# A change to a kernel

A Trainium2 kernel in raw Bass. Each change is traced through the code before it is run; then its result is given, and at the end why.

## The inputs

From the reference program:

~~~python
kernel_name = 'mk_pixart_seq_d4_seqx_r8_194ec7'
~~~

The reference program's inputs, by name, type and shape:

~~~text
x: float32 [4, 512, 128]
cond_1024: float32 [4, 128]
ctx_1024: float32 [4, 77, 128]
mask_BxS2_bf1: bool [4, 77]
mask_SxS_bk0: bool [512, 512]
L0_xcond_adaLN_W: float32 [128, 1152]
L0_xcond_adaLN_b: float32 [1152]
L0_xcond_norm1_w: float32 [128]
L0_xcond_qkv_W: float32 [128, 384]
L0_xcond_attn_out_W: float32 [128, 128]
L0_xcond_normc_w: float32 [128]
L0_xcond_cq_W: float32 [128, 128]
L0_xcond_ck_W: float32 [128, 128]
L0_xcond_cv_W: float32 [128, 128]
L0_xcond_co_W: float32 [128, 128]
L0_xcond_norm2_w: float32 [128]
L0_xcond_mlp_W1: float32 [128, 512]
L0_xcond_mlp_b1: float32 [512]
L0_xcond_mlp_W2: float32 [512, 128]
L0_xcond_mlp_b2: float32 [128]
L1_xcond_ln_gamma: float32 [128]
L1_xcond_ln_beta: float32 [128]
L1_xcond_Wq: float32 [128, 128]
L1_xcond_Wk: float32 [128, 128]
L1_xcond_Wv: float32 [128, 128]
L1_xcond_router_W: float32 [384, 3]
L1_xcond_router_b: float32 [3]
L1_xcond_e_w1: float32 [3, 384, 256]
L1_xcond_e_b1: float32 [3, 256]
L1_xcond_e_w2: float32 [3, 256, 128]
L1_xcond_e_b2: float32 [3, 128]
L1_xcond_gate_w1: float32 [384, 128]
L1_xcond_gate_b1: float32 [128]
L1_xcond_gate_w2: float32 [128, 128]
L1_xcond_gate_b2: float32 [128]
L1_xcond_out_w: float32 [128, 128]
L1_xcond_out_b: float32 [128]
L2_xcond_Wq: float32 [128, 128]
L2_xcond_bq: float32 [128]
L2_xcond_Wkv: float32 [128, 256]
L2_xcond_bkv: float32 [256]
L2_xcond_Wp: float32 [128, 128]
L2_xcond_bp: float32 [128]
L2_xcond_Wss_q: float32 [128, 256]
L2_xcond_bss_q: float32 [256]
L2_xcond_Wss_kv: float32 [128, 256]
L2_xcond_bss_kv: float32 [256]
L3_xcond_W_mod: float32 [128, 768]
L3_xcond_b_mod: float32 [768]
L3_xcond_W_qkv: float32 [128, 384]
L3_xcond_b_qkv: float32 [384]
L3_xcond_W_proj: float32 [128, 128]
L3_xcond_b_proj: float32 [128]
L3_xcond_W_qc: float32 [128, 128]
L3_xcond_b_qc: float32 [128]
L3_xcond_W_kvc: float32 [128, 256]
L3_xcond_b_kvc: float32 [256]
L3_xcond_W_cproj: float32 [128, 128]
L3_xcond_b_cproj: float32 [128]
L3_xcond_W_mlp1: float32 [128, 512]
L3_xcond_b_mlp1: float32 [512]
L3_xcond_W_mlp2: float32 [512, 128]
L3_xcond_b_mlp2: float32 [128]
~~~

## The kernel

This version passes the check below. Parts that the changes do not touch are left out, as marked.

~~~python
from contextlib import ExitStack
import numpy as np
import concourse.bass as bass
from concourse import mybir
F32 = mybir.dt.float32
BF16 = mybir.dt.bfloat16
U8 = mybir.dt.uint8
ALU = mybir.AluOpType
ACT = mybir.ActivationFunctionType
AX = mybir.AxisListType
P = 128
B, T, D = 4, 512, 128
LANES = 2
H, HD = 16, 8
NK = 77
TB = T // P
G = H // 2
HG = 4
E, RH = 3, 256
# ... lines 20 to 26 left out
BIG = 1e30
# ... lines 28 to 33 left out
NMOD = 19
NLN = 9
GATES = (2, 5, 8, 15, 18)
SETUP_W = (("w_ada", 9 * D), ("w_ssq", 2 * D), ("w_sskv", 2 * D), ("w_mod", 6 * D), ("w_out", D),
           ("w_anchor", 7 * D), ("w_e2", 2 * E * D))
EARLY_W = (("cols", 32), ("mod_b", NMOD), ("e_b2", E), ("ident", P), ("tail", 2), ("w_rt", 3 * E), ("w_qkv0", 3 * D),
           ("w_o0", D), ("w_co", D), ("w_p2", D), ("w_pr3", D), ("w_cp3", D), ("w_ck", D), ("w_k1", D),
           ("w_cv", D), ("w_v1", D), ("w_kv2", 2 * D), ("w_kvc3", 2 * D))
# ... lines 42 to 51 stand in the diff
    "ln_stats": ("dve",), "ln_rstd": ("pool",), "ln_norm": ("dve",), "ln_t": ("pe", "act"),
# ... lines 53 to 92 left out
def of(s, *steps):
    return [(s, *step) for step in steps]
def using(resource, items):
    return [("take", resource)] + items + [("give", resource)]
def attention_end(s, a):
    return of(s, ("heads_t", a, 0), ("heads_t", a, 1), ("attn_t", a), ("attn_out", a))
def norm(s, n):
    return of(s, ("ln_stats", n), ("ln_rstd", n), ("ln_norm", n), ("ln_t", n))
# ... lines 101 to 106 left out
def stack_keys(s, a, half):
    return [("take", f"keys{half}")] + of(s, ("stack", a, 1, half))
# ... lines 109 to 115 stand in the diff
        return steps + (keys + rest if s == 0 else rest + keys)
# ... lines 117 to 119 left out
    core = attention(s, a)
# ... lines 121 to 123 left out
def mlp(s, m, n):
# ... lines 125 to 141 stand in the diff
         "proj": (.9, .5), "bias": (1.2,), "mlp_h": (.9, .6), "mlp_out": (3.5, 1.3), "l1_scores": (.8, .6), "l1_exp": (1.2,),
         "l1_probs": (.6,), "l1_probs_t": (.4, .5), "l1_evidence": (.9, .5), "router": (2., .5), "router_exp": (.1,),
         "router_probs": (.5,), "gate_h": (1.7, .6), "expert_h": (1.7, .6), "gate": (1.7, .5), "expert_out": (2., 1.),
# ... lines 145 to 150 stand in the diff
        self.steps, self.waiting = [], []
        self.free = dict.fromkeys(ENGINES, 0.)
        self.at = [dict() for _ in range(LANES)]
# ... lines 154 to 160 left out
    def ready(self, item):
        at, kind = self.at[item[0] % LANES], item[1]
        if kind == "max":
            return max(at.get("stacked", 0.), self.banks["max"][0])
        if kind == "exp":
            return max(at.get(("rows", item[3]), 0.), self.banks["exp"][0])
        if kind in ("max_parts", "max_t", "max_rows"):
            return at.get("maxima", 0.)
        if kind == "stack":
            return at.get("written", 0.)
        return at.get("chain", 0.)
    def run(self, item):
        self.steps.append(item)
        at, kind = self.at[item[0] % LANES], item[1]
        now = self.ready(item)
        for engine, hold in zip(STEPS[kind], self.holds(item)):
# ... lines 177 to 190 left out
            at["tiles"] = now
        elif kind not in ("pv", "ctx_out", "ctx_stack", "bias"):
            at["chain"] = max(now, at.get("chain", 0.))
    def product(self):
        while self.waiting:
            s, _, a, hg, k = step = self.waiting.pop()
            self.free["pe"] = max(self.free["pe"], self.at[s % LANES]["tiles"])
            self.run(step)
            if k == tiles(a) // 4 - 1 and hg % 2:
                at = self.at[s % LANES]
                at["chain"] = max(at["chain"], self.free["pe"] + LINK)
                self.run((s, "pv_out", a, hg // 2))
    def merge(self, lists):
        taken = {}
        def start(lane):
            item = lists[lane][0]
# ... lines 207 to 213 stand in the diff
            if not lanes:
                raise RuntimeError("each sequence waits for the other")
            lane = min(lanes, key=start)
            item = lists[lane].pop(0)
# ... lines 218 to 221 left out
            elif item[0] == "product":
                self.product()
                self.waiting.append(item[1])
# ... lines 225 to 227 left out
            else:
                if item[1] == "heads_t" and self.waiting and self.waiting[0][0] == item[0]:
                    self.product()
# ... lines 231 to 237 stand in the diff
    for e_ in STEPS[step_[1]]:
# ... lines 239 to 244 left out
MAX_STEPS, EXP_STEPS, PV_STEPS = all_of("max"), all_of("exp"), all_of("pv")
# ... lines 246 to 249 left out
def before_in_plan(step, s, *kinds):
    found = None
    for other in PLAN:
        if other == step:
            return found
        if other[1] in kinds and (s is None or s % LANES == other[0] % LANES):
            found = other
def freed_by(step):
    kind, engine = CHAIN[step[1]]
    return engine, (step[0], kind, *step[2:])
def build(nc, io, out):
    ctx = ExitStack()
    with ctx:
# ... lines 263 to 266 left out
        def sem(name):
            return ctx.enter_context(nc.semaphore(name))
        def per(name, shape, dt=F32):
            return [sb(f"{name}{lane}", shape, dt) for lane in range(LANES)] * (B // LANES)
# ... lines 271 to 286 left out
        cols, mod_b, e_b2, ident, tail = w("cols"), w("mod_b"), w("e_b2"), w("ident"), w("tail")
        w_rt = w("w_rt").rearrange("p (c e) -> p c e", c=3)
        w_qkv0, w_o0, w_co, w_p2, w_pr3, w_cp3 = w("w_qkv0"), w("w_o0"), w("w_co"), w("w_p2"), w("w_pr3"), w("w_cp3")
# ... lines 290 to 297 left out
        identb = sb("identb", [P, P], BF16); ones = sb("ones", [P, P])
        mod = sb("mod", [P, NMOD, B]); cond = sb("cond", [P, 2, B]); affine = sb("affine", [P, NLN, 2, B])
        anchors = sb("anchors", [P, 7, B]); rt_all = sb("rt_all", [P, B, E])
        g2_row = sb("g2_row", [1, D]); e2_row = sb("e2_row", [1, E * D])
        bias_b = sb("bias_b", [P, 5, D])
        mask_q = sb("mask_q", [P, TB, T], BF16); mask_k = sb("mask_k", [P, TB, T], BF16)
        eps_pow = sb("eps_pow", [P, 1])
        x = per("x", [P, TB, D])
        stats = per("stats", [P, TB, 6]); mv = per("mv", [P, TB, 2]); var = per("var", [P, TB]); rstd = per("rstd", [P, TB])
        cx = per("cx", [NK, D]); cstats = per("cstats", [NK, 6]); cmv = per("cmv", [NK, 2])
# ... lines 308 to 314 stand in the diff
        ksc = per("ksc", [P, 3, G, 2, NK], BF16); vac = per("vac", [NK, 3, 2, 2, 4, 32]); vc1 = per("vc1", [NK, D])
        qs = per("qs", [P, G, T], BF16); va = per("va", [P, 2, TB, 2, 4, 32])
# ... lines 317 to 327 left out
        xt = per("xt", [P, T]); aot = xt
        ro2 = [xt[s][:, :].rearrange("p (t d) -> p t d", t=TB) for s in range(B)]
        ks = shared("ks", [P, 2, G, T], BF16)
        hid = shared("hid", [P, 2 * E, T])
        qf, r1, r2 = ([[hid[s][:, 2 * i + w, :] for s in range(B)] for w in range(2)] for i in range(3))
        cb = [hid[s][:, 4:6, :].rearrange("p a n -> p (a n)")[:, 0:5 * P].rearrange("p (g m) -> p g m", g=5) for s in range(B)]
        qp = [per("qp", [P, 3, T], BF16),
              [u[s][:, :, :].rearrange("p a n -> p (a n)")[:, 0:3 * T // 2].bitcast(BF16).rearrange("p (c n) -> p c n", c=3) for s in range(B)]]
        evt = shared("evt", [P, T])
# ... lines 337 to 339 left out
        cxt = [pg[s][:, 0:3 * NK].rearrange("p (c n) -> p c n", c=3) for s in range(B)]
        kcr = [pg[s][:, 3 * NK:6 * NK].rearrange("p (c n) -> p c n", c=3) for s in range(B)]
        pr = sb("pr", [P, NSLOT * 4, T])
        scratch = pr[:, :, :].rearrange("p a n -> p (a n)")
        sw = columns(SETUP_W)
        def setup_w(name):
            at, n = column(SETUP_W, name)
            return scratch[:, at:at + n]
        w_ada, w_ssq, w_sskv, w_mod, w_out = (setup_w(n) for n in ("w_ada", "w_ssq", "w_sskv", "w_mod", "w_out"))
        w_anchor = setup_w("w_anchor").rearrange("p (c d) -> p c d", c=7)
# ... lines 350 to 359 stand in the diff
        exb = [ps(f"exb{n}", [P, T]) for n in range(2)]
# ... lines 361 to 367 stand in the diff
        dve_link, pool_link = sem("dve_link"), sem("pool_link")
        x_in = [sem(f"x_in{s}") for s in range(B)]; ctx_in = [sem(f"ctx_in{s}") for s in range(B)]
        cwrit = [sem(f"ctx_parts_written{s}") for s in range(B)]; cread = [sem(f"ctx_stacked{s}") for s in range(B)]
        qwrit = [sem(f"q_parts_written{s}") for s in range(B)]; kwrit = [sem(f"k_parts_written{s}") for s in range(B)]
        qread = [sem(f"q_stacked{s}") for s in range(B)]; kread = [[sem(f"k_stacked{s}_{h}") for h in range(2)] for s in range(B)]
        mrows = [sem(f"max_rows{s}") for s in range(B)]; stored = [sem(f"stored{s}") for s in range(B)]
        def link(eng, s, count, ins):
            ins.then_inc(s, 1)
# ... lines 376 to 399 stand in the diff
                def do(ins):
                    link(dve, dve_link, n, ins)
                dve.memset(ones[:, :], 1.0)
# ... lines 403 to 420 stand in the diff
                dve.tensor_copy(rv[:, :, 1, :], wv[:, :, 0, :])
                for e in range(2):
                    dve.tensor_copy(ks[0][:, e, :, :].rearrange("p g n -> p (g n)"), tail[:, e:e + 1].to_broadcast([P, G * T]))
                    for s in range(LANES):
                        dve.tensor_copy(ksc[s][:, :, :, e, :].rearrange("p l g n -> p (l g) n"),
                                        tail[:, e:e + 1].rearrange("p (a b) -> p a b", a=1).to_broadcast([P, 3 * G, NK]))
# ... lines 427 to 435 stand in the diff
                        dve.tensor_scalar(affine[:, n_, 0, :], affine[:, n_, 0, :], cols[:, C_NW + n_:C_NW + n_ + 1], None, ALU.mult)
                    else:
                        dve.tensor_scalar(affine[:, n_, 0, :], mod[:, sc, :], 1.0, None, ALU.add)
                    dve.tensor_copy(affine[:, n_, 1, :], mod[:, sh, :])
# ... lines 440 to 494 stand in the diff
        with nc.Block(no_gpsimd_drain=True) as block:
            def count(engine, step):
                return ORDER[engine][step]
            def chain_bank(pe, step):
                n = CHAIN_AT[step]
                if n >= 2:
                    engine, taken = freed_by(CHAIN_STEPS[n - 2])
                    pe.wait_ge(done[engine], count(engine, taken))
                return chain[n % 2]
            def bank(step):
                return chain[CHAIN_AT[step] % 2]
            def blocks(ap, n=TB):
                return ap.rearrange("p (t d) -> p t d", t=n)
# ... lines 508 to 512 left out
            def _(sp):
# ... lines 514 to 520 stand in the diff
                    sp.wait_ge(dve_done, count("dve", (s, "ctx_split")))
                    o = c_parts[s].rearrange("l p c n -> p l c n")
                    sp.dma_start(o[:, :, 0:3, :], kcp[s][:, :, :, :]).then_inc(cwrit[s], 16)
                    sp.dma_start(o[:, :, 3:5, :], kcp[s][:, :, 0:2, :]).then_inc(cwrit[s], 16)
                    sp.dma_start(o[:, :, 5, :], kcp[s][:, :, 0, :]).then_inc(cwrit[s], 16)
                def ctx_stack(k, s):
                    sp.wait_ge(cwrit[s], 48)
# ... lines 528 to 543 left out
                def stack(k, s, a, w, half=0):
                    if w == 0:
                        sp.wait_ge(qwrit[s], 48 * (a + 1))
                        sp.dma_start(qs[s][0:STACK, :, :],
                                     q_parts[s].rearrange("(g ed) c n -> (ed c) g n", g=G)).then_inc(qread[s], 16)
                    else:
                        sp.wait_ge(kwrit[s], 48 * (SELF.index(a) + 1))
                        n = CORES.index((s, a))
                        if n:
                            o, oa = CORES[n - 1]
                            sp.wait_ge(pe_done, count("pe", (o, "exp", oa, 2 * half + 1, 15)))
                        v = k_parts[s].rearrange("(g e d) c n -> e (d c) g n", e=2, d=HD)
                        for e in range(2):
                            sp.dma_start(ks[s][48 * e:48 * e + 48, e, 4 * half:4 * half + 4, :],
                                         v[e][:, 4 * half:4 * half + 4]).then_inc(kread[s][half], 16)
# ... lines 559 to 572 left out
            def _(pool):
                n = [0]
                def ctx_norm(k, s):
                    pool.wait_ge(dve_done, count("dve", (s, "ctx_stats")))
                    pool.wait_ge(pe_done, count("pe", (s, "ln_t", 0)))
                    link(pool, pool_link, n, pool.tensor_tensor(crstd[s][:, :], cvar[s][:, :], eps_pow[0:NK, 0:1].to_broadcast([NK, 2]), ALU.pow))
                    for j in range(2):
                        ins = pool.tensor_scalar(cxn[s][:, j, :], cx[s][:, :], cmv[s][:, 0:1], crstd[s][:, j:j + 1], ALU.subtract, ALU.mult)
                    ins.then_inc(pool_done, 1)
                def ln_rstd(k, s, m):
                    pool.wait_ge(dve_done, count("dve", (s, "ln_stats", m)))
                    pool.tensor_tensor(rstd[s][:, :], var[s][:, :], eps_pow[:, 0:1].to_broadcast([P, TB]), ALU.pow).then_inc(pool_done, 1)
                def bias(k, s, m):
                    b = {2: bias_b[:, 0:1, :], 3: g_bias[s][:, 1:2, :], 4: bias_b[:, 2:3, :],
                         5: g_bias[s][:, 0:1, :], 6: g_bias[s][:, 2:3, :]}[m]
                    if m in (3, 5, 6):
                        pool.wait_ge(dve_done, count("dve", (s, "gates", 0 if m == 5 else 1)))
                    pool.wait_ge(dve_done, count("dve", (s, "ln_norm", {2: 4, 3: 5, 4: 6, 5: 2, 6: 7}[m])))
                    pool.tensor_tensor(x[s][:, :, :], x[s][:, :, :], b.to_broadcast([P, TB, D]), ALU.add).then_inc(pool_done, 1)
                parts = locals()
                for step in PLAN:
                    if "pool" in STEPS[step[1]]:
                        parts[step[1]](step, step[0], *step[2:])
            @block.scalar
            def _(act):
                def ctx_t(k, s):
# ... lines 599 to 605 stand in the diff
                        ins = act.activation(dst[par], src[:, :, par, :, :], ACT.Identity)
# ... lines 607 to 619 left out
                def v(k, s, a):
                    act.wait_ge(pe_done, count("pe", k))
                    ins = heads_values([va[s][:, par, :, :, :, 16 * par:16 * par + 8].rearrange("p t h j d -> p (t h) j d") for par in range(2)],
                                       bank(k)[:, :].rearrange("p (th q j d) -> p th q j d", q=2, j=4, d=HD))
# ... lines 624 to 631 stand in the diff
                        act.wait_ge(dve_done, count("dve", reader))
                def proj(k, s, a, w):
# ... lines 634 to 638 left out
                    act.activation(qf[w][s][:, :], bank(k)[:, :], ACT.Identity, **kw).then_inc(act_done, 1)
# ... lines 640 to 665 left out
                def l1_probs_t(k, s):
                    act.wait_ge(pe_done, count("pe", k))
                    act.activation(pt[s][:, :], bank(k)[0:NK, :], ACT.Identity).then_inc(act_done, 1)
                def l1_evidence(k, s):
                    for o in range(B):
                        if PLAN.index((o, "ctx_out")) < PLAN.index(k):
                            act.wait_ge(cwrit[o], 48)
                    act.wait_ge(pe_done, count("pe", k))
                    act.activation(evt[s][:, :], bank(k)[:, :], ACT.Identity).then_inc(act_done, 1)
                def router_exp(k, s):
                    act.wait_ge(dve_done, count("dve", (s, "router")))
# ... lines 677 to 687 stand in the diff
                def mlp_h(k, s, m, c):
# ... lines 689 to 691 left out
                    act.activation(hid[s][:, c, :], bank(k)[:, :], ACT.Gelu_apprx_tanh,
                                   bias=cols[:, C_M1[m] + c:C_M1[m] + c + 1]).then_inc(act_done, 1)
# ... lines 694 to 698 left out
            def _(dve):
# ... lines 700 to 719 stand in the diff
                    if l == 0:
# ... lines 721 to 724 left out
                    else:
                        dve.tensor_tensor(g_pr[s][:, :], w_pr3[:, :], c[:, 0:D], ALU.mult)
# ... lines 727 to 732 stand in the diff
                    do(dve.bn_aggr(cmv[s][:, :], cstats[s][:, :]))
# ... lines 734 to 738 left out
                    dve.tensor_copy(ksc[s][96:97, 0, :, :, :].rearrange("p g e n -> p (g e) n"),
                                    cbias[s][96:97, :].rearrange("p (a n) -> p a n", a=1).to_broadcast([1, 2 * G, NK])).then_inc(dve_done, 1)
                def ctx_k(k, s):
# ... lines 742 to 745 left out
                    dve.tensor_scalar(kc[s][:, 1, :], c[:, 2, :], cols[:, C_K2:C_K2 + 1], None, ALU.add)
# ... lines 747 to 754 stand in the diff
                    dve.tensor_tensor(kcp[s][:, :, 2, :], kcr[s][:, :, :], kcp[s][:, :, 1, :], ALU.subtract).then_inc(dve_done, 1)
                def ln_stats(k, s, m):
                    if m == 0:
                        dve.wait_ge(x_in[s], 16)
# ... lines 759 to 794 left out
                def max(k, s, a, hg, t):
                    dve.wait_ge(pe_done, count("pe", k))
                    b = mxb[MAX_AT[k] % 2]
                    dst = mx[s][:, hg % 2]
                    if a in SELF:
                        g, e, qb = t // 8, t // 4 % 2, t % 4
                        if a == 0:
                            dve.tensor_tensor_reduce(b[:, :], b[:, :], mask_q[:, qb, :], 1.0, -3e38, ALU.add, ALU.max,
                                                     dst[:, qb, g, e:e + 1]).then_inc(dve_done, 1)
                        else:
                            dve.tensor_reduce(dst[:, qb, g, e:e + 1], b[:, :], AX.X, ALU.max).then_inc(dve_done, 1)
                    else:
                        dve.tensor_reduce(dst[:, t, :, :].rearrange("p g e -> p (g e)"),
                                          b[:, 0:4 * NK].rearrange("p (h n) -> p h n", h=4), AX.X, ALU.max).then_inc(dve_done, 1)
# ... lines 809 to 843 left out
                def l1_scores(k, s):
                    dve.wait_ge(pe_done, count("pe", k))
                    do(dve.tensor_reduce(m1[s][:, :], bank(k)[:, 0:TB * NK].rearrange("p (t n) -> p t n", t=TB), AX.X, ALU.max))
                    dve.tensor_scalar(nm1[s][:, :], m1[s][:, :], -SCALE1, None, ALU.mult).then_inc(dve_done, 1)
                def l1_probs(k, s):
                    dve.wait_ge(act_done, count("act", (s, "l1_exp")))
                    do(dve.reciprocal(rs1[s][:, :], s1[s][:, :]))
                    dve.tensor_tensor(es[s][:, :, :], es[s][:, :, :],
                                      rs1[s][:, :].rearrange("p (t a) -> p t a", a=1).to_broadcast([P, TB, NK]), ALU.mult).then_inc(dve_done, 1)
                def over_e(ap):
                    return ap.rearrange("p (t a) -> p t a", a=1).to_broadcast([P, TB, E])
# ... lines 855 to 861 stand in the diff
                    dve.wait_ge(act_done, count("act", (s, "router_exp")))
                    do(dve.tensor_reduce(lsum[s][:, :], lex[s][:, :, :], AX.X, ALU.add))
                    do(dve.reciprocal(lrec[s][:, :], lsum[s][:, :]))
                    dve.tensor_tensor(prob[s][:, :, :], lex[s][:, :, :], over_e(lrec[s][:, :]), ALU.mult).then_inc(dve_done, 1)
# ... lines 866 to 872 left out
                def l1_add(k, s):
# ... lines 874 to 876 left out
                    dve.scalar_tensor_tensor(x[s][:, :, :], ro2[s][:, :, :], 0.5, x[s][:, :, :], ALU.mult, ALU.add).then_inc(dve_done, 1)
                parts_ = locals()
                for step in PLAN:
                    if "dve" in STEPS[step[1]]:
# ... lines 881 to 886 stand in the diff
                    for i, g in enumerate(((0, 1, 2), (3, 4))[l]):
                        ins = pe.matmul(b[:, i * D:(i + 1) * D], cb[s][:, g, :], ident[:, :], start=True, stop=True)
                    ins.then_inc(pe_done, 1)
                def ctx_t(k, s):
                    b = chain_bank(pe, k)
                    pe.wait_ge(pool_done, count("pool", (s, "ctx_norm")))
                    for j in range(3):
                        src = cx[s][:, :] if j == 0 else cxn[s][:, j - 1, :]
# ... lines 895 to 932 left out
                def max(k, s, a, hg, t):
                    if (hg, t) == (0, 0):
                        pe.wait_ge(qread[s], 16 * (a + 1))
                        if a in SELF:
                            pe.wait_ge(kread[s][0], 32 * (SELF.index(a) + 1))
                        elif a == 1:
                            pe.wait_ge(cread[s], 96)
                    if (hg, t) == (2, 0) and a in SELF:
                        pe.wait_ge(kread[s][1], 32 * (SELF.index(a) + 1))
                    n = MAX_AT[k]
                    if n >= 2:
                        pe.wait_ge(dve_done, count("dve", MAX_STEPS[n - 2]))
                    b = mxb[n % 2]
                    R = MASKROW + 1
                    if a in SELF:
                        g, e, qb = 2 * hg + t // 8, t // 4 % 2, t % 4
                        ins = pe.matmul(b[:, :], qs[s][0:R, g, qb * P:(qb + 1) * P], ks[s][0:R, e, g, :], start=True, stop=True)
                    else:
                        for g in range(2):
                            ins = pe.matmul(b[:, g * 2 * NK:(g + 1) * 2 * NK], qs[s][0:R, 2 * hg + g, t * P:(t + 1) * P],
                                            ksc[s][0:R, CL[a], 2 * hg + g, :, :].rearrange("p e n -> p (e n)"), start=True, stop=True)
                    ins.then_inc(pe_done, 1)
                def max_t(k, s, a, hg):
# ... lines 956 to 958 left out
                        ins = pe.transpose(b[0:12, t * P:(t + 1) * P], mp[s][:, hg % 2, t].rearrange("p g c e -> p (g c e)"), identb[:, :])
# ... lines 960 to 965 stand in the diff
                        pe.wait_ge(act_done, count("act", EXP_STEPS[n - 2]))
                    b = exb[n % 2]
                    j, kb = t % 4, t // 4
# ... lines 969 to 1079 left out
def layout(inputs):
    a = {name: np.asarray(v) for name, v in inputs.items()}
    L0, L1, L2, L3 = (lambda name, l=l: a[f"L{l}_xcond_{name}"] for l in range(4))
# ... lines 1083 to 1091 left out
    cols = np.zeros((P, 32), np.float32)
# ... lines 1093 to 1115 left out
    def rotation(f):
# ... lines 1117 to 1123 stand in the diff
    return {name: np.ascontiguousarray(v) for name, v in arrays.items()}
def kernel(**inputs):
# ... lines 1126 to 1128 left out
    arrays = layout(inputs)
    io = {name: nc.dram_tensor(name, v.shape, mybir.dt.from_np(v.dtype), kind="ExternalInput").ap() for name, v in arrays.items()}
# ... lines 1131 to 1134 left out
~~~

## The check

Each version is built for the chip and then run in the instruction-level simulator with its race detector on. The run must end, and the outputs must be finite and agree with the reference within bounds. A version can fail by a data race, a semaphore race, a deadlock, NaN or inf, wrong values, a read of memory that it has not written, or a refusal by the build. The simulator fills memory that was never written with NaN and refuses most reads of bytes that still belong to an earlier tile.

## Change 1, to the kernel above

~~~diff
--- before.py
+++ after.py
@@ -42,10 +42,11 @@
 LATE_W = (("w_cq", D), ("w_m10", FC * P), ("w_m20", FC * D), ("w_q1", D), ("w_e1", 2 * E * RH), ("w_g1", 2 * D),
           ("w_g2", D), ("w_q2", D), ("w_qkv3", 3 * D), ("w_qc3", D), ("w_m11", FC * P), ("w_m21", FC * D))
 C_NW, C_GB, C_M1, C_E1, C_G1, C_Q2, C_K2, C_V2, C_QKV3, C_QC, C_KVC = 0, 3, (5, 9), 13, 19, 20, 21, 22, 23, 26, 27
-R_M2, R_P2, R_PR3, R_CP3, R_OUT, R_G2, NROW = (0, 1), 2, 3, 4, 5, 6, 7
+R_P2, R_PR3, R_CP3, R_OUT, NROW = 0, 1, 2, 3, 4
 ENGINES = ("pe", "act", "dve", "pool", "sp")
 STEPS = {
-    "load": ("sp",), "select": ("dve",), "gate_cols": ("dve",), "ctx_stats": ("dve",), "ctx_norm": ("pool",),
+    "mask_t": ("pe", "dve"), "bias_rows": ("pe", "dve"), "anchors_": ("pe", "dve"), "e2_t": ("pe", "dve"), "e2_out": ("pe", "dve"),
+    "load": ("sp",), "gate_cols": ("dve",), "ctx_stats": ("dve",), "ctx_norm": ("pool",),
     "gates": ("pe", "dve"),
     "ctx_t": ("pe", "act"), "ctx_k": ("pe", "dve"), "ctx_v": ("pe", "act"), "ctx_split": ("dve",),
     "ctx_out": ("sp",), "ctx_stack": ("sp",),
@@ -109,7 +110,7 @@
 def self_in(s, a, n):
     if a == 0:
         q, k = (of(s, ("rope", w, 0), ("rope", w, 1)) for w in range(2))
-        steps = (of(s, ("load",), ("select",)) + norm(s, n) + of(s, ("ctx_stats",))
+        steps = (of(s, ("load",)) + norm(s, n) + of(s, ("ctx_stats",))
                  + using("hidden", q + split(s, a, 0) + k + of(s, ("stack", a, 0)) + split(s, a, 1)))
         keys = stack_keys(s, a, 0) + stack_keys(s, a, 1)
         rest = of(s, ("v", a)) + conditioning(s)
@@ -125,17 +126,21 @@
     return norm(s, n) + of(s, ("bias", 5 + m)) + using("hidden", [("bunch", of(s, *[("mlp_h", m, c) for c in range(FC)]))]
                                                        + of(s, ("mlp_out", m)))
 def layer1(s):
-    return (norm(s, 3) + using("hidden", of(s, ("proj", 5, 0), ("l1_scores",)))
-            + using("gates", of(s, ("l1_exp",), ("l1_probs",), ("l1_probs_t",), ("l1_evidence",),
+    return (norm(s, 3) + using("hidden", of(s, ("proj", 5, 0)) + [("bunch", of(s, ("l1_scores",), ("l1_exp",)))])
+            + using("gates", of(s, ("l1_probs",), ("l1_probs_t",), ("l1_evidence",),
                                 ("router",), ("router_exp",), ("router_probs",))
                     + using("hidden", [("bunch", of(s, ("gate_h",), *[("expert_h", i) for i in range(2 * E)]))]
                             + of(s, ("gate",), *[("expert_out", t) for t in range(TB)])))
             + of(s, ("l1_add",)))
+def tables():
+    return using("tiles", using("gates", of(1, *[("mask_t", kb) for kb in range(TB)], ("bias_rows",), ("anchors_",),
+                                            ("e2_t", 0), ("e2_t", 1), ("e2_out", 0), ("e2_out", 1), ("e2_out", 2))))
 def sequence(s):
     return (self_in(s, 0, 0) + attention(s, 0) + attention_end(s, 0) + cross(s, 1, 1) + mlp(s, 0, 2) + layer1(s)
             + cross(s, 2, 4) + self_in(s, 3, 5) + attention(s, 3) + attention_end(s, 3) + cross(s, 4, 6) + mlp(s, 1, 7)
             + of(s, ("store",)))
-HOLDS = {"select": (.4,), "ln_stats": (1.4,), "ln_rstd": (1.,), "ln_norm": (1.,), "ctx_stats": (2.,), "ln_t": (.8, .7),
+HOLDS = {"mask_t": (.3, .7), "bias_rows": (1.2, .5), "anchors_": (3., .2), "e2_t": (.6, .5), "e2_out": (.9, .5),
+         "ln_stats": (1.4,), "ln_rstd": (1.,), "ln_norm": (1.,), "ctx_stats": (2.,), "ln_t": (.8, .7),
          "ctx_norm": (2.7,), "rope": (.9, 1.), "part1": (.5,), "parts": (1.8,), "v": (.9, .5), "ctx_t": (.2, .5),
          "ctx_k": (.8, .8), "gate_cols": (.7,), "ctx_v": (.9, .8), "gates": (.5, .8), "ctx_split": (1.6,), "max_parts": (.7,),
          "max_t": (.2, .3), "pv": (.9,), "pv_out": (.5,), "heads_t": (.4, .8), "attn_t": (.4, .5), "attn_out": (.9, .6),
@@ -145,6 +150,7 @@
          "l1_add": (1.3,), "load": (1.4,), "store": (.5,), "part1_out": (.5,), "parts_out": (.9,), "stack": (.9,),
          "ctx_out": (1.4,), "ctx_stack": (2.7,), "max_rows": (.9,)}
 LINK, LANDED = .5, 2.
+FAIR = .015
 AHEAD = .5
 class Order:
     def __init__(self):
@@ -207,7 +213,7 @@
             if item[0] in ("take", "give", "product"):
                 return 0.
             step = item[1][0] if item[0] == "bunch" else item
-            at = max(self.free[STEPS[step[1]][0]], self.ready(step))
+            at = max(self.free[STEPS[step[1]][0]], self.ready(step)) - FAIR * len(lists[lane])
             return at - (0. if step[1] in ("max", "exp") else AHEAD)
         while any(lists):
             lanes = [lane for lane in range(LANES) if lists[lane] and not (lists[lane][0][0] == "take" and lists[lane][0][1] in taken)]
@@ -231,7 +237,9 @@
                 self.run(item)
         return self.steps
 def plan():
-    return Order().merge([[item for s in range(lane, B, LANES) for item in sequence(s)] for lane in range(LANES)])
+    lists = [[item for s in range(lane, B, LANES) for item in sequence(s)] for lane in range(LANES)]
+    lists[1] = tables() + lists[1]
+    return Order().merge(lists)
 PLAN = plan()
 ORDER = {e: {} for e in ENGINES}
 for step_ in PLAN:
@@ -308,7 +316,6 @@
         cvar = per("cvar", [NK, 2]); crstd = per("crstd", [NK, 2])
         cmask = per("cmask", [P, NK], U8); cmaskf = per("cmaskf", [P, NK]); cany = per("cany", [P, 1])
         cbias = per("cbias", [P, NK], BF16)
-        aff = per("aff", [P, NLN, 2]); anc = per("anc", [P, 7]); rt_b = per("rt_b", [P, E]); gcol = per("gcol", [P, 5])
         g_o0 = per("g_o0", [P, D]); g_co = per("g_co", [P, D]); g_pr = per("g_pr", [P, D])
         g_mlp = per("g_mlp", [P, 2, D]); g_bias = per("g_bias", [P, 3, D])
         kc1 = per("kc1", [P, NK])
@@ -350,10 +357,10 @@
         w_e2 = setup_w("w_e2").rearrange("p (n d) -> p n d", n=2 * E)
         w_e2t = scratch[:, sw:sw + 2 * E * P].rearrange("p (e r) -> p e r", e=2 * E)
         mask_u = scratch[:, sw + 2 * E * P:sw + 2 * E * P + T].bitcast(U8).rearrange("p (t k) -> p t k", t=TB)
-        rows = hid[0][0:1, 0:2, :].rearrange("p a n -> p (a n)")[:, 0:NROW * D].rearrange("p (r d) -> p r d", r=NROW)
-        bvb = hid[0][:, 2, 0:3 * P].rearrange("p (a m) -> p a m", a=3)
-        cb_all = hid[0][:, 3, :].rearrange("p (b m) -> p b m", b=B)
-        rt_row = hid[0][0:1, 4, 0:E]
+        cb_all = scratch[:, sw + 2 * E * P:sw + 2 * E * P + B * P].rearrange("p (b m) -> p b m", b=B)
+        bvb = scratch[:, sw + 2 * E * P + T:sw + 2 * E * P + T + 3 * P].rearrange("p (a m) -> p a m", a=3)
+        rows = evt[0][0:1, :].rearrange("p (r d) -> p r d", r=NROW)
+        rt_row = scratch[0:1, sw + 2 * E * P + T + 3 * P:sw + 2 * E * P + T + 3 * P + E]
         chain = [ps(f"chain{n}", [P, T]) for n in range(2)]
         pvb = [ps(f"pvb{lane}", [P, T]) for lane in range(LANES)] * (B // LANES)
         mxb = [ps(f"mxb{n}", [P, T]) for n in range(2)]
@@ -361,7 +368,7 @@
         q_parts = [nc.dram_tensor(f"q_parts{lane}", [P, COMBOS, T], BF16).ap() for lane in range(LANES)] * (B // LANES)
         k_parts = [nc.dram_tensor(f"k_parts{lane}", [P, COMBOS, T], BF16).ap() for lane in range(LANES)] * (B // LANES)
         c_parts = [nc.dram_tensor(f"c_parts{lane}", [3, P, COMBOS, NK], BF16).ap() for lane in range(LANES)] * (B // LANES)
-        loaded, loaded_mask, loaded_late = sem("loaded"), sem("loaded_mask"), sem("loaded_late")
+        loaded, loaded_cond, loaded_mask, loaded_late = sem("loaded"), sem("loaded_cond"), sem("loaded_mask"), sem("loaded_late")
         set_pe, set_act, set_dve = sem("set_pe"), sem("set_act"), sem("set_dve")
         done = {e: sem(f"{e}_done") for e in ENGINES if e != "sp"}
         pe_done, act_done, dve_done, pool_done = (done[e] for e in ENGINES[:4])
@@ -376,24 +383,32 @@
             count[0] += 1
             eng.wait_ge(s, count[0])
         with nc.Block() as block:
-            LOADS = 16 * 7
+            LOADS = 16 * 8
             @block.sync
             def _(sp):
                 sp.dma_start(scratch[:, 0:sw], io["setup_w"]).then_inc(loaded, 16)
                 sp.dma_start(early[:, :], io["early_w"]).then_inc(loaded, 16)
+                for s in range(LANES):
+                    sp.dma_start(x[s][:, :, :], io["x"][s:s + 1].rearrange("a (t p) d -> p (a t) d", p=P)).then_inc(x_in[s], 16)
+                sp.dma_start(bias_b[:, 3:5, :], io["mlp_bias"].rearrange("(a r) d -> a r d", a=1).to_broadcast([P, 2, D])).then_inc(loaded, 16)
+                sp.dma_start(g2_row[0:1, :], io["gate_bias"]).then_inc(loaded, 16)
+                sp.dma_start(rows[0:1, :, :], io["bias_rows"].rearrange("(a r) d -> a r d", a=1)).then_inc(loaded, 16)
+                sp.dma_start(rt_row[0:1, :], io["L1_xcond_router_b"].rearrange("(a e) -> a e", a=1)).then_inc(loaded, 16)
                 sp.dma_start(late[:, :], io["late_w"]).then_inc(loaded_late, 16)
             @block.scalar
             def _(act):
-                act.dma_start(cond[:, 0, :], io["cond_t"]).then_inc(loaded, 16)
+                act.dma_start(cond[:, 0, :], io["cond_t"]).then_inc(loaded_cond, 16)
                 act.dma_start(mask_u[:, :, :], io["mask_SxS_bk0"].rearrange("(a p) k -> p a k", p=P)).then_inc(loaded_mask, 16)
                 act.dma_start(cos[:, :], io["c_cos"]).then_inc(loaded, 16)
                 act.dma_start(sin[:, :], io["c_sin"]).then_inc(loaded, 16)
-                act.dma_start(rows[0:1, :, :], io["bias_rows"].rearrange("(a r) d -> a r d", a=1)).then_inc(loaded, 16)
-                act.dma_start(rt_row[0:1, :], io["L1_xcond_router_b"].rearrange("(a e) -> a e", a=1)).then_inc(loaded, 16)
-                act.wait_ge(loaded, LOADS)
+                act.wait_ge(loaded_cond, 16)
                 act.activation(cond[:, 1, :], cond[:, 0, :], ACT.Silu).then_inc(set_act, 1)
             MODW = ([(w_ada, c, 0) for c in range(9)] + [(w_ssq, c, 1) for c in range(2)]
                     + [(w_sskv, c, 1) for c in range(2)] + [(w_mod, c, 1) for c in range(6)])
+            @block.gpsimd
+            def _(pool):
+                for s in range(LANES):
+                    pool.memset(qs[s][96:128, :, :], 1.0)
             @block.vector
             def _(dve):
                 n = [0]
@@ -403,18 +418,18 @@
                 dve.memset(eps_pow[:, :], -0.5)
                 for s in range(LANES):
                     dve.memset(va[s][:, :, :, :, :, :], 0.0)
-                    dve.memset(vac[s][:, :, :, :, :, :], 0.0)
-                    do(dve.memset(qs[s][96:128, :, :], 1.0))
+                    do(dve.memset(vac[s][:, :, :, :, :, :], 0.0))
                     for par in range(2):
                         dve.memset(va[s][:, par, :, :, :, 16 * par + 8:16 * par + 16], 1.0)
                         dve.memset(vac[s][:, :, par, :, :, 16 * par + 8:16 * par + 16], 1.0)
                 dve.wait_ge(loaded_mask, 16)
-                dve.tensor_scalar(mask_q[:, :, :], mask_u[:, :, :], 1.0, BIG, ALU.subtract, ALU.mult)
+                do(dve.tensor_scalar(mask_q[:, :, :], mask_u[:, :, :], 1.0, BIG, ALU.subtract, ALU.mult))
+                dve.wait_ge(loaded_cond, 16)
+                dve.tensor_copy(cb_all[:, :, :], cond[:, 0, :].rearrange("p (b a) -> p b a", a=1).to_broadcast([P, B, P]))
                 dve.wait_ge(loaded, LOADS)
-                dve.tensor_copy(identb[:, :], ident[:, :])
                 for i, c in enumerate((C_V2, C_QKV3 + 2, C_KVC + 1)):
                     dve.tensor_copy(bvb[:, i, :], cols[:, c:c + 1].to_broadcast([P, P]))
-                dve.tensor_copy(cb_all[:, :, :], cond[:, 0, :].rearrange("p (b a) -> p b a", a=1).to_broadcast([P, B, P])).then_inc(set_dve, 1)
+                dve.tensor_copy(identb[:, :], ident[:, :])
                 wv = w_qkv0[:, 0:2 * D].rearrange("p (h r d) -> p h r d", r=2, d=HD // 2)
                 rv = w_rot[:, :].rearrange("p (h r d) -> p h r d", r=2, d=HD // 2)
                 dve.tensor_scalar(rv[:, :, 0, :], wv[:, :, 1, :], -1.0, None, ALU.mult)
@@ -427,9 +442,6 @@
                 dve.wait_ge(set_pe, 1)
                 do(dve.tensor_tensor(mod[:, :, :], chain[0][:, 0:NMOD * B].rearrange("p (c b) -> p c b", b=B),
                                      mod_b[:, :].rearrange("p (c a) -> p c a", a=1).to_broadcast([P, NMOD, B]), ALU.add))
-                dve.tensor_tensor(anchors[:, :, :], chain[0][:, NMOD * B:(NMOD + 7) * B].rearrange("p (c b) -> p c b", b=B),
-                                  cols[:, C_E1:C_E1 + 7].rearrange("p (c a) -> p c a", a=1).to_broadcast([P, 7, B]), ALU.add)
-                dve.tensor_copy(rt_all[:, :, :], chain[0][:, (NMOD + 7) * B:(NMOD + 7) * B + B * E].rearrange("p (b e) -> p b e", b=B))
                 for n_, (sh, sc) in ((0, (0, 1)), (1, (3, 4)), (2, (6, 7)), (4, (10, 9)), (5, (13, 14)), (7, (16, 17)), (8, (12, 11))):
                     if n_ < 3:
                         do(dve.tensor_scalar(affine[:, n_, 0, :], mod[:, sc, :], 1.0, None, ALU.add))
@@ -440,55 +452,12 @@
                 for k in range(2):
                     dve.tensor_copy(affine[:, 3, k, :], cols[:, C_GB + k:C_GB + k + 1].to_broadcast([P, B]))
                     dve.memset(affine[:, 6, k, :], 1.0 - k)
-                dve.wait_ge(set_pe, 2)
-                dve.tensor_copy(bias_b[:, 0:4, :], chain[1][:, :].rearrange("p (a d) -> p a d", a=4))
-                dve.tensor_copy(bias_b[:, 4, :], pvb[1][:, 0:D])
-                dve.tensor_copy(g2_row[0:1, :], rows[0:1, R_G2, :])
-                dve.wait_ge(set_pe, 3)
-                dve.tensor_copy(w_e2t[:, 0:4, :], mxb[0][:, :].rearrange("p (a r) -> p a r", a=4))
-                dve.tensor_copy(w_e2t[:, 4:6, :], mxb[1][:, 0:2 * P].rearrange("p (a r) -> p a r", a=2)).then_inc(set_dve, 1)
-                for kb in range(TB):
-                    dve.wait_ge(set_pe, 4 + kb)
-                    dve.tensor_copy(mask_k[:, kb, :], chain[kb % 2][:, :].bitcast(BF16)[:, 0:T]).then_inc(set_dve, 1)
-                dve.wait_ge(set_pe, 8)
-                dve.tensor_copy(w_e2o[:, 0:4, :], exb[0][:, :].rearrange("p (a r) -> p a r", a=4))
-                dve.tensor_copy(w_e2o[:, 4:6, :], exb[1][:, 0:2 * P].rearrange("p (a r) -> p a r", a=2))
-                dve.tensor_copy(e2_row[0:1, :], pvb[0][0:1, 0:E * D])
             @block.tensor
             def _(pe):
                 pe.wait_ge(loaded, LOADS)
                 pe.wait_ge(set_act, 1)
-                pe.wait_ge(set_dve, 1)
                 for n, (wt, c, which) in enumerate(MODW):
-                    pe.matmul(chain[0][:, n * B:(n + 1) * B], wt[:, c * D:(c + 1) * D], cond[:, which, :], start=True, stop=True)
-                for i in range(7):
-                    pe.matmul(chain[0][:, (NMOD + i) * B:(NMOD + i + 1) * B], w_anchor[:, i, :], cond[:, 0, :], start=True, stop=True)
-                for b in range(B):
-                    o = chain[0][:, (NMOD + 7) * B + b * E:(NMOD + 7) * B + (b + 1) * E]
-                    pe.matmul(o, cb_all[:, b, :], w_rt[:, 2, :], start=True, stop=False)
-                    mm = pe.matmul(o, ones[0:1, :], rt_row[0:1, :], start=False, stop=True)
-                mm.then_inc(set_pe, 1)
-                for n, (wt, r) in enumerate(((w_p2, R_P2), (w_pr3, R_PR3), (w_cp3, R_CP3))):
-                    pe.matmul(chain[1][:, n * D:(n + 1) * D], bvb[:, n, :], wt, start=True, stop=False)
-                    pe.matmul(chain[1][:, n * D:(n + 1) * D], ones[0:1, :], rows[0:1, r, :], start=False, stop=True)
-                pe.matmul(chain[1][:, 3 * D:4 * D], ones[0:1, :], rows[0:1, R_M2[0], :], start=True, stop=True)
-                pe.matmul(pvb[1][:, 0:D], ones[0:1, :], rows[0:1, R_M2[1], :], start=True, stop=True).then_inc(set_pe, 1)
-                for n in range(2 * E):
-                    mm = pe.transpose(mxb[n // 4][:, (n % 4) * P:(n % 4 + 1) * P], w_e2[:, n, :], ident[:, :])
-                mm.then_inc(set_pe, 1)
-                pe.wait_ge(set_dve, 2)
-                for kb in range(TB):
-                    if kb > 1:
-                        pe.wait_ge(set_dve, 1 + kb)
-                    for t in range(TB):
-                        mm = pe.transpose(chain[kb % 2][:, :].bitcast(BF16)[:, t * P:(t + 1) * P],
-                                          mask_q[:, t, kb * P:(kb + 1) * P], identb[:, :])
-                    mm.then_inc(set_pe, 1)
-                for n in range(2 * E):
-                    pe.matmul(exb[n // 4][:, (n % 4) * D:(n % 4 + 1) * D], w_e2t[:, n, :], w_out[:, :], start=True, stop=True)
-                for e in range(E):
-                    pe.matmul(pvb[0][0:1, e * D:(e + 1) * D], e_b2[:, e:e + 1], w_out[:, :], start=True, stop=False)
-                    mm = pe.matmul(pvb[0][0:1, e * D:(e + 1) * D], ones[0:1, 0:1], rows[0:1, R_OUT, :], start=False, stop=True)
+                    mm = pe.matmul(chain[0][:, n * B:(n + 1) * B], wt[:, c * D:(c + 1) * D], cond[:, which, :], start=True, stop=True)
                 mm.then_inc(set_pe, 1)
         nc.gpsimd.sem_clear(dve_link)
         nc.all_engine_barrier(sem_only=True)
@@ -514,7 +483,7 @@
                 def load(k, s):
                     if s >= LANES:
                         sp.wait_ge(stored[s - LANES], 16)
-                    sp.dma_start(x[s][:, :, :], io["x"][s:s + 1].rearrange("a (t p) d -> p (a t) d", p=P)).then_inc(x_in[s], 16)
+                        sp.dma_start(x[s][:, :, :], io["x"][s:s + 1].rearrange("a (t p) d -> p (a t) d", p=P)).then_inc(x_in[s], 16)
                     sp.dma_start(cx[s][:, :], io["ctx_1024"][s:s + 1].rearrange("a k d -> k (a d)")).then_inc(ctx_in[s], 16)
                     sp.dma_start(cmask[s][:, :], io["mask_BxS2_bf1"][s:s + 1].to_broadcast([P, NK])).then_inc(ctx_in[s], 16)
                 def ctx_out(k, s):
@@ -599,7 +568,7 @@
                     act.wait_ge(pe_done, count("pe", k))
                     c = blocks(bank(k)[:, 0:3 * NK], 3)
                     act.activation(cxt[s][:, 0, :], c[:, 0, :], ACT.Identity)
-                    act.activation(cxt[s][:, 1, :], c[:, 1, :], ACT.Identity, scale=aff[s][:, 8, 0:1], bias=aff[s][:, 8, 1:2])
+                    act.activation(cxt[s][:, 1, :], c[:, 1, :], ACT.Identity, scale=affine[:, 8, 0, s:s + 1], bias=affine[:, 8, 1, s:s + 1])
                     act.activation(cxt[s][:, 2, :], c[:, 2, :], ACT.Identity).then_inc(act_done, 1)
                 def heads_values(dst, src):
                     for par in range(2):
@@ -624,8 +593,8 @@
                     ins.then_inc(act_done, 1)
                 def ln_t(k, s, m):
                     act.wait_ge(pe_done, count("pe", k))
-                    act.activation(xt[s][:, :], bank(k)[:, :], ACT.Identity, scale=aff[s][:, m, 0:1],
-                                   bias=aff[s][:, m, 1:2]).then_inc(act_done, 1)
+                    act.activation(xt[s][:, :], bank(k)[:, :], ACT.Identity, scale=affine[:, m, 0, s:s + 1],
+                                   bias=affine[:, m, 1, s:s + 1]).then_inc(act_done, 1)
                 def hid_free(k):
                     reader = before_in_plan(k, None, "parts")
                     if reader:
@@ -677,11 +646,11 @@
                     act.activation(lex[s][:, :, :], lsub[s][:, :, :], ACT.Exp).then_inc(act_done, 1)
                 def expert_h(k, s, i):
                     act.wait_ge(pe_done, count("pe", k))
-                    act.activation(hid[s][:, i, :], bank(k)[:, :], ACT.Silu, bias=anc[s][:, i:i + 1]).then_inc(act_done, 1)
+                    act.activation(hid[s][:, i, :], bank(k)[:, :], ACT.Silu, bias=anchors[:, i, s:s + 1]).then_inc(act_done, 1)
                 def gate_h(k, s):
                     hid_free(k)
                     act.wait_ge(pe_done, count("pe", k))
-                    act.activation(gh[s][:, :], bank(k)[:, :], ACT.Silu, bias=anc[s][:, 6:7]).then_inc(act_done, 1)
+                    act.activation(gh[s][:, :], bank(k)[:, :], ACT.Silu, bias=anchors[:, 6, s:s + 1]).then_inc(act_done, 1)
                 def gate(k, s):
                     act.wait_ge(pe_done, count("pe", k))
                     act.activation(gt[s][:, :, :], blocks(bank(k)[:, :]), ACT.Tanh, scale=0.5).then_inc(act_done, 1)
@@ -700,20 +669,12 @@
                 n = [0]
                 def do(ins):
                     link(dve, dve_link, n, ins)
-                def select(k, s):
-                    def own(dst, src):
-                        return dve.tensor_copy(dst, src.rearrange("p n a -> p (n a)"))
-                    dve.tensor_copy(aff[s][:, :, :], affine[:, :, :, s:s + 1].rearrange("p n k a -> p n (k a)"))
-                    own(anc[s][:, :], anchors[:, :, s:s + 1])
-                    dve.tensor_copy(rt_b[s][:, :], rt_all[:, s:s + 1, :].rearrange("p a e -> p (a e)"))
-                    own(gcol[s][:, 0:3], mod[:, GATES[0]:GATES[2] + 1:3, s:s + 1])
-                    own(gcol[s][:, 3:5], mod[:, GATES[3]:GATES[4] + 1:3, s:s + 1]).then_inc(dve_done, 1)
                 def gate_cols(k, s):
                     reader = before_in_plan(k, None, "mlp_out", "expert_out")
                     if reader:
                         dve.wait_ge(pe_done, count("pe", reader))
-                    dve.wait_ge(dve_done, count("dve", (s, "select")))
-                    dve.tensor_copy(cb[s][:, :, :], gcol[s][:, :].rearrange("p (g a) -> p g a", a=1).to_broadcast([P, 5, P])).then_inc(dve_done, 1)
+                    dve.tensor_copy(cb[s][:, 0:3, :], mod[:, GATES[0]:GATES[2] + 1:3, s:s + 1].to_broadcast([P, 3, P]))
+                    dve.tensor_copy(cb[s][:, 3:5, :], mod[:, GATES[3]:GATES[4] + 1:3, s:s + 1].to_broadcast([P, 2, P])).then_inc(dve_done, 1)
                 def gates(k, s, l):
                     dve.wait_ge(pe_done, count("pe", k))
                     c = bank(k)
@@ -727,6 +688,28 @@
                         dve.tensor_tensor(g_bias[s][:, 1, :], bias_b[:, 1, :], c[:, 0:D], ALU.mult)
                         dve.tensor_tensor(g_bias[s][:, 2, :], bias_b[:, 4, :], c[:, D:2 * D], ALU.mult)
                         dve.tensor_copy(g_mlp[s][:, 1, :], c[:, D:2 * D]).then_inc(dve_done, 1)
+                def mask_t(k, s, kb):
+                    dve.wait_ge(pe_done, count("pe", k))
+                    dve.tensor_copy(mask_k[:, kb, :], bank(k)[:, :].bitcast(BF16)[:, 0:T]).then_inc(dve_done, 1)
+                def bias_rows(k, s):
+                    dve.wait_ge(pe_done, count("pe", k))
+                    dve.tensor_copy(bias_b[:, 0:3, :], blocks(bank(k)[:, 0:3 * D], 3)).then_inc(dve_done, 1)
+                def anchors_(k, s):
+                    dve.wait_ge(pe_done, count("pe", k))
+                    dve.tensor_tensor(anchors[:, :, :], bank(k)[:, 0:7 * B].rearrange("p (c b) -> p c b", b=B),
+                                      cols[:, C_E1:C_E1 + 7].rearrange("p (c a) -> p c a", a=1).to_broadcast([P, 7, B]), ALU.add)
+                    dve.tensor_copy(rt_all[:, :, :], bank(k)[:, 7 * B:7 * B + B * E].rearrange("p (b e) -> p b e", b=B)).then_inc(dve_done, 1)
+                def e2_t(k, s, i):
+                    dve.wait_ge(pe_done, count("pe", k))
+                    m = (4, 2)[i]
+                    dve.tensor_copy(w_e2t[:, 4 * i:4 * i + m, :], blocks(bank(k)[:, 0:m * P], m)).then_inc(dve_done, 1)
+                def e2_out(k, s, i):
+                    dve.wait_ge(pe_done, count("pe", k))
+                    if i < 2:
+                        m = (4, 2)[i]
+                        dve.tensor_copy(w_e2o[:, 4 * i:4 * i + m, :], blocks(bank(k)[:, 0:m * D], m)).then_inc(dve_done, 1)
+                    else:
+                        dve.tensor_copy(e2_row[0:1, :], bank(k)[0:1, 0:E * D]).then_inc(dve_done, 1)
                 def ctx_stats(k, s):
                     dve.wait_ge(ctx_in[s], 32)
                     do(dve.bn_stats(cstats[s][:, :], cx[s][:, :]))
@@ -747,8 +730,9 @@
                     dve.tensor_scalar(kc[s][:, 2, :], c[:, 3, :], cols[:, C_KVC:C_KVC + 1], None, ALU.add).then_inc(dve_done, 1)
                 def ctx_split(k, s):
                     dve.wait_ge(dve_done, count("dve", (s, "ctx_k")))
-                    if s:
-                        dve.wait_ge(cwrit[s - 1], 48)
+                    written = before_in_plan(k, None, "ctx_out")
+                    if written:
+                        dve.wait_ge(cwrit[written[0]], 48)
                     do(dve.tensor_copy(kcp[s][:, :, 0, :], kc[s][:, 0:3, :]))
                     do(dve.tensor_tensor(kcr[s][:, :, :], kc[s][:, 0:3, :], kcp[s][:, :, 0, :], ALU.subtract))
                     do(dve.tensor_copy(kcp[s][:, :, 1, :], kcr[s][:, :, :]))
@@ -855,7 +839,7 @@
                 def router(k, s):
                     dve.wait_ge(pe_done, count("pe", k))
                     do(dve.tensor_tensor(lg[s][:, :, :], bank(k)[:, 0:TB * E].rearrange("p (t e) -> p t e", t=TB),
-                                         rt_b[s][:, :].rearrange("p (a e) -> p a e", a=1).to_broadcast([P, TB, E]), ALU.add))
+                                         rt_all[:, s:s + 1, :].to_broadcast([P, TB, E]), ALU.add))
                     do(dve.tensor_reduce(lm[s][:, :], lg[s][:, :, :], AX.X, ALU.max))
                     dve.tensor_tensor(lsub[s][:, :, :], lg[s][:, :, :], over_e(lm[s][:, :]), ALU.subtract).then_inc(dve_done, 1)
                 def router_probs(k, s):
@@ -881,6 +865,42 @@
                         parts_[step[1]](step, step[0], *step[2:])
             @block.tensor
             def _(pe):
+                def mask_t(k, s, kb):
+                    b = chain_bank(pe, k)[:, :].bitcast(BF16)
+                    for t in range(TB):
+                        ins = pe.transpose(b[:, t * P:(t + 1) * P], mask_q[:, t, kb * P:(kb + 1) * P], identb[:, :])
+                    ins.then_inc(pe_done, 1)
+                def bias_rows(k, s):
+                    b = chain_bank(pe, k)
+                    for n, (wt, r) in enumerate(((w_p2, R_P2), (w_pr3, R_PR3), (w_cp3, R_CP3))):
+                        pe.matmul(b[:, n * D:(n + 1) * D], bvb[:, n, :], wt, start=True, stop=False)
+                        ins = pe.matmul(b[:, n * D:(n + 1) * D], ones[0:1, :], rows[0:1, r, :], start=False, stop=True)
+                    ins.then_inc(pe_done, 1)
+                def anchors_(k, s):
+                    b = chain_bank(pe, k)
+                    for i in range(7):
+                        pe.matmul(b[:, i * B:(i + 1) * B], w_anchor[:, i, :], cond[:, 0, :], start=True, stop=True)
+                    for n in range(B):
+                        o = b[:, 7 * B + n * E:7 * B + (n + 1) * E]
+                        pe.matmul(o, cb_all[:, n, :], w_rt[:, 2, :], start=True, stop=False)
+                        ins = pe.matmul(o, ones[0:1, :], rt_row[0:1, :], start=False, stop=True)
+                    ins.then_inc(pe_done, 1)
+                def e2_t(k, s, i):
+                    b = chain_bank(pe, k)
+                    for n in range((4, 2)[i]):
+                        ins = pe.transpose(b[:, n * P:(n + 1) * P], w_e2[:, 4 * i + n, :], ident[:, :])
+                    ins.then_inc(pe_done, 1)
+                def e2_out(k, s, i):
+                    b = chain_bank(pe, k)
+                    if i < 2:
+                        pe.wait_ge(dve_done, count("dve", (s, "e2_t", i)))
+                        for n in range((4, 2)[i]):
+                            ins = pe.matmul(b[:, n * D:(n + 1) * D], w_e2t[:, 4 * i + n, :], w_out[:, :], start=True, stop=True)
+                    else:
+                        for e in range(E):
+                            pe.matmul(b[0:1, e * D:(e + 1) * D], e_b2[:, e:e + 1], w_out[:, :], start=True, stop=False)
+                            ins = pe.matmul(b[0:1, e * D:(e + 1) * D], ones[0:1, 0:1], rows[0:1, R_OUT, :], start=False, stop=True)
+                    ins.then_inc(pe_done, 1)
                 def gates(k, s, l):
                     b = chain_bank(pe, k)
                     pe.wait_ge(dve_done, count("dve", (s, "gate_cols")))
@@ -960,6 +980,8 @@
                     ins.then_inc(pe_done, 1)
                 def exp(k, s, a, hg, t):
                     n = EXP_AT[k]
+                    if k == EXP_STEPS[0]:
+                        pe.wait_ge(dve_done, count("dve", (1, "mask_t", TB - 1)))
                     if t == 0:
                         pe.wait_ge(mrows[s], 32 * (4 * a + hg + 1))
                     if n >= 2:
@@ -1117,7 +1139,9 @@
         return np.tile(f(emb).astype(np.float32).T, (H, 1))
     arrays = {name: a[name] for name in ("x", "ctx_1024", "mask_BxS2_bf1", "mask_SxS_bk0", "L1_xcond_router_b")}
     arrays["cond_t"] = a["cond_1024"].T
-    arrays["bias_rows"] = np.stack([L0("mlp_b2"), L3("b_mlp2"), L2("bp"), L3("b_proj"), L3("b_cproj"), L1("out_b"), L1("gate_b2")])
+    arrays["bias_rows"] = np.stack([L2("bp"), L3("b_proj"), L3("b_cproj"), L1("out_b")])
+    arrays["mlp_bias"] = np.stack([L0("mlp_b2"), L3("b_mlp2")])
+    arrays["gate_bias"] = L1("gate_b2")[None]
     for name, table in (("setup_w", SETUP_W), ("early_w", EARLY_W), ("late_w", LATE_W)):
         arrays[name] = np.concatenate([parts[part] for part, _ in table], axis=1)
     arrays["c_cos"], arrays["c_sin"] = rotation(np.cos), rotation(np.sin)
~~~

### Trace

1. The diff in order.
- R_* renumbered (`R_P2..R_OUT` = 0..3, NROW 4). STEPS gains five PE+DVE kinds and loses `select`.
- `layer1` bunches `l1_scores` with `l1_exp`, outside "gates". `tables()` is prepended to lane 1. The merge key gains `FAIR`.
- `aff`, `anc`, `rt_b`, `gcol` are removed.
- `cb_all`, `bvb`, `rt_row` move into scratch (which is `pr`), and `rows` into `evt[0]`.
- New semaphore `loaded_cond`; LOADS becomes 128. The x loads of both lanes, `mlp_bias` and `gate_bias` are issued in setup. The `qs` memset goes to Pool.
- Setup PE/DVE table work moves into the main block through the chain banks.
- Readers of `aff` etc. now read `affine`, `anchors`, `rt_all`, `mod`. `ctx_split` waits on the planned predecessor. The first exp waits for `mask_t`.

2. Is 128 reachable on `loaded`? SP posts setup_w, early_w, mlp_bias, gate_bias, rows and rt_row, which is 6; ACT posts cos and sin, which is 2. That gives 8*16 = 128. `cond` has `loaded_cond` and the mask has `loaded_mask`, so no shared count is ambiguous. PE drops `set_dve`, but its first matmuls read `cond` and setup weights only; `set_act` follows ACT's `act.wait_ge(loaded_cond, 16)`, so both halves of `cond` are covered. `set_pe` reaches 1 and DVE waits for 1. Closed.

3. Scratch layout. sw = 33*128 = 4224. `w_e2t` takes 4224..4992, `mask_u` and `cb_all` both 4992..5504, `bvb` 5504..5888, `rt_row` 5888..5891. The old end was 5504, so NSLOT*2048 is at least 6144 and the tail fits. `cb_all` lies exactly on `mask_u`. Is the mask still being read? `do(dve.tensor_scalar(mask_q...mask_u...))` waits for its own completion before the `cb_all` copy. The mask DMA was awaited before it. Closed.

4. Pool memset of `qs[s][96:128]`. DVE no longer writes those bytes, and the stack DMA writes `qs[s][0:STACK]`. The first `nc.Block()` lacks `no_gpsimd_drain=True`, and an all-engine barrier follows before any PE read. bf16 memset in SBUF is an ordinary Pool operation. The DVE memset pair still ends in a linked `vac` memset before the 1.0 writes.

5. x loads. `x_in[s]` for s = 0,1 gets 16 in setup; `load` now issues x only for s >= 2, after `stored[s-2]`. `ln_stats` waits `x_in[s]` >= 16, one increment per semaphore. Closed.

6. Table steps on the chain banks. PE calls `chain_bank(pe, k)`, which waits for the reader two chain steps back; DVE waits `pe_done` at its own count. The CHAIN mapping for the new kinds is among left-out lines. `e2_out` 0 and 1 wait for `e2_t` 0 and 1, then read `w_e2t[0:4]` and `[4:6]`. In `bias_rows`, each column group does start=True then start=False before the next group starts; the later start clears bits but, as the Trainium skill's PSUM page says, not data, and finished groups no longer accumulate. The same holds in `anchors_` and `e2_out` 2. Sizes: 3*128 = 384, 28+12 = 40, 4*128 = 512 columns, each within a bank.

7. Can exp overwrite scratch while tables still need it? "tiles" is held over the tables; whether attention takes the same name is in left-out lines. If it does, all table matmuls precede the first exp on PE. ACT writes `pr` after `pe_done` of exp, and the tensor-engine page states that matmuls complete in program order. The first exp also waits for `(1, "mask_t", 3)`, covering `mask_k`.

8. Can sequence 0 reach "gates" or "tiles" before lane 1 takes them? A take scores 0, while lane 0's steps score time - 0.015*len - 0.5. With about 1400 items the offset is near 21 us. Lane 0 by then has done load, norm (about 9), q rope (about 18), the q split and the first k rope, and still has the second k rope, k split, stack and v before `conditioning(0)`. So lane 1's takes should win first; the length is an estimate, but it would need to be more than half as large again to reverse the order. Afterwards lane 1's table steps carry the same fairness credit and proceed.

9. `rows` in `evt[0]`. `l1_evidence` waits for `cwrit`, so context parts plausibly live in `evt`; "gates" should then keep `ctx_split` after `e2_out` 2. In DVE order, `e2_out`'s DVE part waits for its PE reads before any later `ctx_split` write. No other printed write hits `evt` earlier. Closed as far as printed.

10. `ctx_split` order. Old code waited `cwrit[s-1]`; the new one uses `before_in_plan(k, None, "ctx_out")` and waits `cwrit[written[0]]` >= 48, three DMAs of 16. This follows any lane order that FAIR produces.

11. Moved readers. `affine[:, m, 0, s:s+1]` is [P,1], written in setup for all n 0..8, before the barrier. `anchors` for ACT: `expert_h` waits PE, which long before waited for the DVE reader of `anchors_` to reuse its bank. `rt_all[:, s:s+1, :]` broadcasts [P,1,E] to [P,4,E]. In `gate_cols`, `mod[:, 2:9:3]` gives 2,5,8 and `15:19:3` gives 15,18; shapes 3 and 2 match `cb`. The dropped wait on `select` guarded only `gcol`.

12. `bias_b`. 0:3 comes from `bias_rows` (bp, b_proj, b_cproj), and 3:5 from DMA with mlp_b2, b_mlp2; the old indices held the same rows. Pool's `bias` waits a later `ln_norm` on DVE. `e2_row` is ready before PE's late use through bank reuse, and `g2_row` through PE's wait for `loaded` >= LOADS in setup.

13. `l1_exp` outside "gates". Does `es` alias a gates-protected buffer? Its allocation is left out. The printed accesses use `es[s]` and `s1[s]` in order, and bunching keeps the ACT reader of the score bank adjacent, so no chain wait crosses a take. No printed conflict.

14. Weighing: no fault is certain on the printed lines. The riskiest new access is scratch/`evt` table data read in the main block; it closes by the two takes at the head of lane 1 and by `e2_out` preceding the first exp on in-order PE. The residual risk is the left-out aliases and chain map. The forecast is a pass.

Verdict before the run: it passes the check (chance of passing: 77 in 100).

### Result

The version passed the check.

## Why change 1 passed

A near version failed with a data race:

~~~text
RaceCondition: Serialization hazard (Pool instruction with Q7 core 6 writing SBUF partitions 96-111 then Pool instruction with Q7 core 0 writing SBUF partitions 96-111): the earlier instruction is Pool instruction #5 and engine Pool is only synchronized with Pool instructions through #4 when the current instruction issues; two Q7 cores both reading, or both writing, the same 16 SBUF partitions at the same time can corrupt data and hang the Pool engine (seen on trn2 hardware). Make the Pool engine wait for the earlier instruction's completion before it issues the current one.
Earlier instruction:
[cut]
~~~

From that version to this one:

~~~diff
--- before.py
+++ after.py
@@ -408,5 +408,4 @@
             @block.gpsimd
             def _(pool):
-                pool.memset(eps_pow[:, :], -0.5)
                 for s in range(LANES):
                     pool.memset(qs[s][96:128, :, :], 1.0)
@@ -417,4 +416,5 @@
                     link(dve, dve_link, n, ins)
                 dve.memset(ones[:, :], 1.0)
+                dve.memset(eps_pow[:, :], -0.5)
                 for s in range(LANES):
                     dve.memset(va[s][:, :, :, :, :, :], 0.0)
~~~

The added Pool block is where this version could most easily have broken. It issues `pool.memset(qs[s][96:128, :, :], 1.0)` twice with nothing between. Cores count from the operand's start partition, so both memsets start at 96: core 0 has 96-111 and core 1 has 112-127 each time. No partition changes core.

The near version put `pool.memset(eps_pow[:, :], -0.5)` in front. That operand spans all 128 partitions from 0, so core 6 writes 96-111. The next `qs` memset gives 96-111 to core 0 with no wait. The message's cores fit this pair; it is likely the first `qs` memset, since the instructions are cut. The buffers differ, so shared bytes are not needed.

Here `dve.memset(eps_pow[:, :], -0.5)` keeps the full-width write off Pool. Later Pool work, such as `pool.tensor_tensor(rstd[s][:, :], ...)`, starts at 0 but comes after the setup block and `nc.all_engine_barrier(sem_only=True)`. That also orders the DVE write of `eps_pow` before Pool reads it. The GPSIMD page agrees that consecutive Pool instructions are no barrier between cores, though its example is a stale read. A chip run of this version: not run.

The trace in hindsight. The forecast was right. Step 4 met the deciding lines, the Pool memset, but closed them on byte ownership, the barrier and legality; it never asked which Q7 cores serve partitions 96-127 in consecutive Pool instructions, the one point the near version shows can fail. The recounts hold: 8 loads give 128, scratch ends at 5891, and the bank uses are 384, 40 and 512 columns. Step 8 rests on an estimated plan length; steps 6, 7, 9 and 13 lean on the left-out chain map, the "tiles" taker and the aliases of `evt` and `es`. The pass settles those doubts for the simulator only.

To carry over. When setup work moves to the Pool engine, compare the start partitions of consecutive Pool instructions with no wait between them: different starts can give the same 16 partitions to different Q7 cores, even in unrelated buffers.
